# A change to a kernel

A Trainium2 kernel in Tile for eight cores. Each change is traced through the code before it is run; then its result is given, and at the end why.

## The inputs

From the reference program:

~~~python
kernel_name = 'mk_xattn_ffn_d1_seqx_r8_baec4b'
~~~

The reference program's inputs, by name, type and shape, before any split over the cores:

~~~text
x: bfloat16 [4, 256, 128]
ctx_1024: bfloat16 [4, 1601, 128]
L0_xattn_Wq: bfloat16 [128, 128]
L0_xattn_bq: bfloat16 [128]
L0_xattn_Wk: bfloat16 [128, 128]
L0_xattn_bk: bfloat16 [128]
L0_xattn_Wv: bfloat16 [128, 128]
L0_xattn_bv: bfloat16 [128]
L0_xattn_Wo: bfloat16 [128, 128]
L0_xattn_bo: bfloat16 [128]
L0_ffn_Wr: bfloat16 [8, 128]
L0_ffn_W1: bfloat16 [8, 128, 512]
L0_ffn_b1: bfloat16 [8, 512]
L0_ffn_Wo: bfloat16 [512, 128]
L0_ffn_bo: bfloat16 [128]
L0_ffn_gamma: bfloat16 [128]
L0_ffn_beta: bfloat16 [128]
~~~

## The kernel

This version passes the check below.

~~~python
from contextlib import ExitStack
from concourse import mybir
from concourse.masks import make_identity
A = mybir.AluOpType
AF = mybir.ActivationFunctionType
X = mybir.AxisListType.X
BF = mybir.dt.bfloat16
F32 = mybir.dt.float32
U32 = mybir.dt.uint32
I32 = mybir.dt.int32
NK = 1601
NC = 13
NKP = NC * 128
H = 16
TGT = 801.0
TOPK = 800
COUNT_TOL = 6.0
DEN_MAX = 1.0e30
NCOUNT = 5
GROUPS = [(0, 4), (4, 4), (8, 4), (12, 4)]
START = [0.0, 0.5, 2.4, 3.7]
ON_ACT = [[0, 0, 0, 1, 1], [0, 0, 1, 1, 1], [0, 1, 1, 1, 0], [1, 1, 0, 0, 0]]
ON_PE = [[0, 0, 2, 2, 2], [0, 2, 2, 2, 1], [2, 1, 1, 0, 0], [1, 0, 0, 0, 0]]
FAST = {(0, 0), (0, 1), (1, 0), (3, 3), (3, 4)}
def input_shard_spec():
    return {
        "x": (("core_a", "core_b"), "hbm", None),
        "ctx_1024": (("core_a", "core_b"), None, None),
    }
def kernel(tc, ins, outs):
    nc = tc.nc
    with (
        ExitStack() as ES,
        tc.sbuf_pool(name="cst", bufs=1) as C,
        tc.sbuf_pool(name="work", bufs=1) as W,
        tc.sbuf_pool(name="rot", bufs=3) as R,
    ):
        zer = C.tile([128, 512], BF, name="zer")
        nc.vector.memset(zer[:], 0.0)
        ctx = C.tile([128, NC, 128], BF, name="ctx")
        nc.vector.memset(ctx[:, 12, :], 0.0)
        cin = ins["ctx_1024"][0]
        nc.sync.dma_start(out=ctx[:, 0:12, :], in_=cin[0:1536, :].rearrange("(p c) d -> p c d", c=12))
        xt = C.tile([128, 128], BF, name="xt")
        nc.scalar.dma_start(out=xt[:], in_=ins["x"][0])
        wraw = C.tile([128, 4, 128], BF, name="wraw")
        wnames = ["L0_xattn_Wk", "L0_xattn_Wq", "L0_xattn_Wv", "L0_xattn_Wo"]
        nc.sync.dma_start(out=wraw[:, 0, :], in_=ins[wnames[0]][:, :])
        nc.sync.dma_start(out=ctx[0:65, 12, :], in_=cin[1536:1601, :])
        nc.scalar.dma_start(out=wraw[:, 1, :], in_=ins[wnames[1]][:, :])
        bq = C.tile([128, 1], BF, name="bq")
        nc.sync.dma_start(out=bq[:], in_=ins["L0_xattn_bq"][:].rearrange("(p o) -> p o", o=1))
        nc.sync.dma_start(out=wraw[:, 2, :], in_=ins[wnames[2]][:, :])
        nc.sync.dma_start(out=wraw[:, 3, :], in_=ins[wnames[3]][:, :])
        wr = C.tile([8, 128], BF, name="wr")
        nc.sync.dma_start(out=wr[:], in_=ins["L0_ffn_Wr"][:, :])
        bcs = C.tile([128, 4, 128], BF, name="bcs")
        for i, n in enumerate(["L0_xattn_bv", "L0_ffn_gamma", "L0_ffn_beta", "L0_xattn_bo"]):
            nc.sync.dma_start(out=bcs[:, i, :], in_=ins[n][:].rearrange("(o d) -> o d", o=1).broadcast_to([128, 128]))
        brow = C.tile([1, 128], BF, name="brow")
        nc.sync.dma_start(out=brow[:], in_=ins["L0_ffn_bo"][:].rearrange("(o d) -> o d", o=1))
        b1 = C.tile([8, 512], BF, name="b1")
        nc.sync.dma_start(out=b1[:], in_=ins["L0_ffn_b1"][:, :])
        w1 = C.tile([128, 8, 512], BF, name="w1")
        nc.sync.dma_start(out=w1[:], in_=ins["L0_ffn_W1"].rearrange("e d i -> d e i"))
        wo2 = C.tile([128, 4, 128], BF, name="wo2")
        nc.sync.dma_start(out=wo2[:], in_=ins["L0_ffn_Wo"].rearrange("(c p) d -> p c d", p=128))
        idb = C.tile([128, 128], BF, name="idb")
        make_identity(nc, idb[:])
        hmf = C.tile([128, 16], F32, name="hmf")
        nc.gpsimd.memset(hmf[:], 1.0)
        nc.gpsimd.affine_select(out=hmf[:], in_=hmf[:], compare_op=A.is_ge, fill=0.0, base=0,
                                pattern=[[-8, 16]], channel_multiplier=1)
        nc.gpsimd.affine_select(out=hmf[:], in_=hmf[:], compare_op=A.is_ge, fill=0.0, base=7,
                                pattern=[[8, 16]], channel_multiplier=-1)
        mhalf = C.tile([128, 1], F32, name="mhalf")
        nc.vector.memset(mhalf[:], -0.5)
        mone = C.tile([128, 1], F32, name="mone")
        nc.vector.memset(mone[:], -1.0)
        ones = C.tile([128, 128], BF, name="ones")
        nc.vector.memset(ones[:], 1.0)
        hmb = C.tile([128, 16], BF, name="hmb")
        negi = C.tile([128, 128], BF, name="negi")
        cT = C.tile([128, NKP], BF, name="cT")
        kT = C.tile([128, NKP], BF, name="kT")
        nc.vector.memset(kT[:, NK:NKP], 0.0)
        wT = C.tile([128, 4, 128], BF, name="wT")
        wkT, wqT, wvT, woT = (wT[:, i, :] for i in range(4))
        qT = W.tile([128, 128], BF, name="qT")
        qz = W.tile([128, 16, 128], BF, name="qz")
        kmean = W.tile([128, 1], F32, name="kmean")
        def head_mask(h, eng):
            eng.tensor_scalar(qz[:, h, :], qT[:], hmf[:, h:h + 1], None, op0=A.mult)
        bqf = W.tile([128, 1], F32, name="bqf")
        sums = W.tile([128, 1], F32, name="sums")
        mhl = W.tile([128, 2], BF, name="mhl")
        nkm = W.tile([128, 1], F32, name="nkm")
        xn = W.tile([128, 128], BF, name="xn")
        xnT = W.tile([128, 128], BF, name="xnT")
        ET = mybir.EngineType
        PM = ES.enter_context(tc.psum_pool(name="misc", bufs=1, reuse_waits="tile"))
        with tc.psum_pool(name="pro", bufs=1) as PP, tc.manual_schedule(engines={ET.PE, ET.DVE, ET.Activation}):
            warm = PP.tile([128, 512], F32, name="warm")
            qps = PP.tile([128, 512], F32, name="qps")
            mps = qps[:, 384:388]
            qpb = qps[:].bitcast(BF)
            wps = warm[:].bitcast(BF)
            cps = [PP.tile([128, 512], BF, name=f"cps{j}") for j in range(3)] + [wps[:, 512:640]]
            def flip(c):
                nc.tensor.transpose(cps[c // 4][:, (c % 4) * 128:(c % 4 + 1) * 128], ctx[:, c, :], idb[:])
            def kproj(lo, hi):
                kps = PP.tile([128, 512], F32, tag="kps", name="kps", bufs=2)
                nc.tensor.matmul(kps[:, 0:hi - lo], wkT, cT[:, lo:hi], start=True, stop=True)
                return kps
            for i in range(7):
                nc.tensor.matmul(warm[:], zer[:, 0:128], zer[:], start=True, stop=True)
            st1 = W.tile([128, 6], F32, name="l1s")
            ag = W.tile([128, 2], F32, name="l1a")
            rs = W.tile([128, 1], F32, name="l1r")
            nc.vector.bn_stats(out=st1[:], in_=xt[:])
            nc.vector.bn_aggr(out=ag[:], in_=st1[:])
            nc.vector.tensor_scalar(rs[:], ag[:, 1:2], 1e-5, None, op0=A.add)
            nc.gpsimd.tensor_tensor(rs[:], rs[:], mhalf[:], op=A.pow)
            nc.gpsimd.tensor_scalar(bqf[:], bq[:], 1.0, None, op0=A.mult)
            for c in range(4):
                flip(c)
            nc.scalar.copy(cT[:, 0:512], cps[0][:])
            nc.tensor.transpose(wps[:, 0:128], wraw[:, 0, :], idb[:])
            nc.vector.tensor_copy(wkT, wps[:, 0:128])
            for c in range(NC):
                nc.tensor.matmul(mps[:, 0:1], ctx[:, c, :], ones[:, 0:1], start=c == 0, stop=c == NC - 1)
            nc.vector.tensor_copy(sums[:], mps[:, 0:1])
            nc.vector.tensor_scalar(mhl[:, 0:1], sums[:], 1.0 / NK, None, op0=A.mult)
            nc.vector.scalar_tensor_tensor(mhl[:, 1:2], sums[:], 1.0 / NK, mhl[:, 0:1], op0=A.mult, op1=A.subtract)
            for c in range(4, 8):
                flip(c)
            nc.vector.tensor_copy(cT[:, 512:1024], cps[1][:])
            nc.tensor.matmul(mps[:, 2:4], wkT, mhl[:], start=True, stop=True)
            for c in range(8, 13):
                flip(c)
            nc.scalar.copy(cT[:, 1024:1536], cps[2][:])
            nc.vector.tensor_reduce(kmean[:], mps[:, 2:4], axis=X, op=A.add)
            nc.vector.tensor_scalar(xn[:], xt[:], ag[:, 0:1], rs[:, 0:1], op0=A.subtract, op1=A.mult)
            nc.vector.tensor_scalar(nkm[:], kmean[:], -1.0, None, op0=A.mult)
            nc.tensor.transpose(qpb[:, 0:128], wraw[:, 1, :], idb[:])
            nc.vector.tensor_copy(wqT, qpb[:, 0:128])
            k0 = kproj(0, 512)
            nc.scalar.activation(kT[:, 0:512], k0[:], AF.Identity, bias=nkm[:, 0:1])
            nc.tensor.transpose(qpb[:, 128:256], xn[:], idb[:])
            nc.vector.tensor_copy(xnT[:], qpb[:, 128:256])
            k1 = kproj(512, 1024)
            nc.vector.tensor_copy(cT[:, 1536:1664], cps[3][:, 0:128])
            nc.tensor.matmul(qps[:, 256:384], wqT, xnT[:], start=True, stop=True)
            nc.vector.tensor_scalar(kT[:, 512:1024], k1[:], kmean[:, 0:1], None, op0=A.subtract)
            nc.vector.tensor_scalar(qT[:], qps[:, 256:384], bqf[:, 0:1], 8.0 ** -0.5, op0=A.add, op1=A.mult)
            k2 = kproj(1024, 1536)
            nc.scalar.activation(kT[:, 1024:1536], k2[:], AF.Identity, bias=nkm[:, 0:1])
            head_mask(0, nc.vector)
            k3 = kproj(1536, NK)
            nc.vector.tensor_scalar(kT[:, 1536:NK], k3[:, 0:NK - 1536], kmean[:, 0:1], None, op0=A.subtract)
            gps = PM.tile([128, 512], F32, tag="m", name="gps")
            for c in range(NC):
                nc.tensor.matmul(gps[:, 0:128], ctx[:, c, :], ctx[:, c, :], start=c == 0, stop=c == NC - 1)
            for h in range(1, 8):
                head_mask(h, nc.vector)
            nc.vector.tensor_copy(hmb[:], hmf[:])
        PB = ES.enter_context(tc.psum_pool(name="big", bufs=3, reuse_waits="tile"))
        PO = ES.enter_context(tc.psum_pool(name="acc", bufs=1, reuse_waits="tile"))
        nc.gpsimd.tensor_scalar(negi[:], idb[:], -1.0e30, None, op0=A.mult)
        y = C.tile([128, H, NKP], BF, name="y")
        nc.gpsimd.memset(y[:, :, NK:NKP], 0.0)
        def scores(h, split):
            for j in range(2):
                lo, hi = (0, 1024) if j == 0 else (1024, NK)
                yps = PB.tile([128, 1024], F32, tag="big", name="yps")
                for a in range(lo, hi, 512):
                    b = min(hi, a + 512)
                    nc.tensor.matmul(yps[:, a - lo:b - lo], qz[:, h, :], kT[:, a:b], start=True, stop=True)
                if split and j == 1:
                    nc.vector.tensor_copy(y[:, h, lo:hi], yps[:, 0:hi - lo])
                else:
                    nc.scalar.copy(y[:, h, lo:hi], yps[:, 0:hi - lo])
        half = C.tile([128, 1], F32, name="half")
        nc.gpsimd.memset(half[:], 0.5)
        kmz = W.tile([128, 16], BF, name="kmz")
        nc.gpsimd.tensor_scalar(kmz[:], hmf[:], kmean[:, 0:1], None, op0=A.mult)
        gram = W.tile([128, 128], BF, name="gram")
        t1 = W.tile([128, 128], BF, name="t1")
        cvb = W.tile([128, 128], BF, name="cvb")
        prod = W.tile([128, 128], BF, name="prod")
        sg = W.tile([128, 16], F32, name="sg")
        mu = W.tile([128, 16], F32, name="mu")
        def spread():
            nc.vector.tensor_scalar(gram[:], gps[:, 0:128], 1.0 / NK, None, op0=A.mult)
            t1p = PM.tile([128, 512], F32, tag="m", name="t1p")
            nc.tensor.matmul(t1p[:, 0:128], gram[:], wkT, start=True, stop=True)
            yield
            nc.vector.tensor_copy(t1[:], t1p[:, 0:128])
            cvp = PM.tile([128, 512], F32, tag="m", name="cvp")
            nc.tensor.matmul(cvp[:, 0:128], wkT, t1[:], start=True, stop=True)
            yield
            nc.vector.tensor_tensor(cvb[:].rearrange("p (h d) -> p h d", d=8),
                                    cvp[:, 0:128].rearrange("p (h d) -> p h d", d=8),
                                    hmf[:].rearrange("p (h o) -> p h o", o=1).broadcast_to([128, 16, 8]), op=A.mult)
            qcp = PM.tile([128, 512], F32, tag="m", name="qcp")
            nc.tensor.matmul(qcp[:, 0:128], cvb[:], qT[:], start=True, stop=True)
            yield
            nc.vector.tensor_tensor(prod[:], qcp[:, 0:128], qT[:], op=A.mult)
            s2p = PM.tile([128, 512], F32, tag="m", name="s2p")
            nc.tensor.matmul(s2p[:, 0:16], prod[:], hmb[:], start=True, stop=True)
            nc.tensor.matmul(s2p[:, 16:32], qT[:], kmz[:], start=True, stop=True)
            yield
            nc.vector.tensor_copy(mu[:], s2p[:, 16:32])
            yield
            nc.vector.tensor_tensor(sg[:], mu[:], mu[:], op=A.mult)
            yield
            nc.vector.tensor_tensor(sg[:], s2p[:, 0:16], sg[:], op=A.subtract)
            yield
            nc.vector.tensor_scalar(sg[:], sg[:], 1e-30, None, op0=A.max)
            bracket(0)
            bracket(1)
            bracket(2)
            bracket(3)
            yield
            for h in range(8, H, 2):
                head_mask(h, nc.vector)
                head_mask(h + 1, nc.vector)
                yield
            wvp = PM.tile([128, 1024], BF, tag="m", name="wvp")
            for i in (2, 3):
                nc.tensor.transpose(wvp[:, (i - 2) * 128:(i - 1) * 128], wraw[:, i, :], idb[:])
            nc.vector.tensor_copy(wT[:, 2:4, :], wvp[:, 0:256].rearrange("p (a b) -> p a b", a=2))
            yield
        vx = C.tile([128, NC, 16, 9], BF, name="vx")
        def values():
            nc.gpsimd.memset(vx[:, :, :, 8:9], 1.0)
            nc.gpsimd.memset(vx[64:128, 12, :, 8:9], 0.0)
            nc.gpsimd.memset(vx[64:65, 12, :, 8:9], 1.0)
            for j in range(2):
                n = 8 if j == 0 else 5
                vps = PB.tile([128, 1024], F32, tag="big", name="vps")
                for c in range(n):
                    cc = j * 8 + c
                    nc.tensor.matmul(vps[:, c * 128:(c + 1) * 128], cT[:, cc * 128:(cc + 1) * 128], wvT, start=True, stop=True)
                nc.scalar.copy(vx[:, j * 8:j * 8 + n, :, 0:8],
                               vps[:, 0:n * 128].rearrange("p (c h d) -> p c h d", c=n, h=16))
        iota = C.tile([128, 8], F32, name="iota")
        wom = W.tile([128, 8], BF, name="wom")
        lx = W.tile([128, 8], F32, name="lx")
        xf = W.tile([128, 128], F32, name="xf")
        def router_prep():
            for e in range(8):
                nc.gpsimd.memset(iota[:, e:e + 1], float(e))
            idf = C.tile([128, 128], F32, name="idf")
            nc.gpsimd.tensor_scalar(idf[:], idb[:], 1.0, None, op0=A.mult)
            wrm = W.tile([8, 1], F32, name="wrm")
            wrd = W.tile([8, 128], F32, name="wrd")
            nc.scalar.activation(wrd[:], wr[:], AF.Identity, scale=1.0 / 128, accum_out=wrm[:])
            wrc = W.tile([8, 128], F32, name="wrc")
            nc.gpsimd.tensor_scalar(wrc[:], wr[:], wrm[:, 0:1], None, op0=A.subtract)
            wrp = PB.tile([128, 1024], F32, tag="big", name="wrp")
            nc.tensor.transpose(wrp[:, 0:8], wrc[:], idf[0:8, 0:8])
            wrT = W.tile([128, 8], F32, name="wrT")
            nc.scalar.copy(wrT[:], wrp[:, 0:8])
            wof = W.tile([128, 128], F32, name="wof")
            nc.gpsimd.tensor_scalar(wof[:], wraw[:, 3, :], 1.0, None, op0=A.mult)
            womp = PB.tile([128, 1024], F32, tag="big", name="womp")
            nc.tensor.matmul(womp[:, 0:8], wof[:], wrT[:], start=True, stop=True)
            nc.scalar.copy(wom[:], womp[:, 0:8])
            nc.gpsimd.tensor_tensor(xf[:], xt[:], bcs[:, 3, :], op=A.add)
            xtp = PB.tile([128, 1024], F32, tag="big", name="xtp")
            nc.tensor.transpose(xtp[:, 0:128], xf[:], idf[:])
            xbT = W.tile([128, 128], F32, name="xbT")
            nc.scalar.copy(xbT[:], xtp[:, 0:128])
            lxp = PB.tile([128, 1024], F32, tag="big", name="lxp")
            nc.tensor.matmul(lxp[:, 0:8], xbT[:], wrT[:], start=True, stop=True)
            nc.scalar.copy(lx[:], lxp[:, 0:8])
        ops_ = PO.tile([128, 512], F32, tag="o", name="ops_")
        nc.tensor.matmul(ops_[:, 0:144], zer[:, 0:128], zer[:, 0:144], start=True, stop=False)
        st = []
        for h0, n in GROUPS:
            sl = W.tile([128, 2, 2, n], F32, name=f"sl{h0}")
            te = W.tile([128, 2, n], F32, name=f"te{h0}")
            nc.gpsimd.memset(te[:, 0, :], 0.0)
            nc.gpsimd.memset(sl[:, 0, 1, :], TGT + 0.39894 * NK)
            nc.gpsimd.memset(sl[:, 1, 1, :], TGT - 0.39894 * NK)
            st.append(dict(sl=sl, hi=sl[:, 0], lo=sl[:, 1], te=te, d=W.tile([128, 2, n], F32, name=f"d{h0}"),
                           xx=W.tile([128, 2, 2, n], F32, name=f"xx{h0}"), yy=W.tile([128, 2, 2, n], F32, name=f"yy{h0}"),
                           mk=W.tile([128, 3, n], F32, name=f"mk{h0}"), u=W.tile([128, n], F32, name=f"u{h0}"),
                           pm=W.tile([128, 2, n], U32, name=f"pm{h0}")))
        def bracket(g):
            h0, n = GROUPS[g]
            nc.gpsimd.tensor_tensor(st[g]["hi"][:, 0, :], sg[:, h0:h0 + n], half[:].broadcast_to([128, n]), op=A.pow)
            nc.gpsimd.tensor_scalar(st[g]["lo"][:, 0, :], st[g]["hi"][:, 0, :], -1.0, None, op0=A.mult)
        def finish(h):
            for j in range(2):
                n = 7 if j == 0 else 6
                fps = PB.tile([128, 1024], F32, tag="big", name="fps")
                for c in range(n):
                    cc = j * 7 + c
                    nc.tensor.matmul(fps[:, c * 128:(c + 1) * 128], kT[:, cc * 128:(cc + 1) * 128],
                                     qz[:, h, :], start=True, stop=False)
                    nc.tensor.matmul(fps[:, c * 128:(c + 1) * 128],
                                     y[:, h, cc * 128:(cc + 1) * 128],
                                     negi[:], start=False, stop=True)
                pt = R.tile([128, 7, 128], BF, name="pt")
                nc.scalar.activation(pt[:, 0:n, :], fps[:, 0:n * 128].rearrange("p (c q) -> p c q", c=n), AF.Exp)
                for c in range(n):
                    cc = j * 7 + c
                    nc.tensor.matmul(ops_[:, h * 9:h * 9 + 9], pt[:, c, :], vx[:, cc, h, :],
                                     start=False, stop=False, skip_group_check=True)
        def count(g, p):
            s_ = st[g]
            lo, hi, te, d, pm, sl, xx, yy, mk, u = (
                s_[k] for k in ("lo", "hi", "te", "d", "pm", "sl", "xx", "yy", "mk", "u"))
            h0, n = GROUPS[g]
            na, nm = ON_ACT[g][p], ON_PE[g][p]
            v = nc.vector
            sa = R.tile([128, 2], F32, name="sa", bufs=8) if na else None
            acc = PM.tile([128, 512], F32, tag="m", name="acc") if nm else None
            for k in range(na):
                i = n - na + k
                du = R.tile([128, NK], BF, name="adump", bufs=2)
                with tc.high_priority(offset=200):
                    nc.scalar.activation(du[:], y[:, h0 + i, 0:NK], AF.Sign, scale=-1.0, bias=te[:, 0, i:i + 1],
                                         accum_out=sa[:, k:k + 1])
            def one(i):
                if i < nm:
                    mm = R.tile([128, NK], BF, name="mm", bufs=4)
                    v.tensor_scalar(mm[:], y[:, h0 + i, 0:NK], te[:, 0, i:i + 1], None, op0=A.is_lt)
                    with tc.high_priority(offset=200):
                        for c in range(26):
                            w = min(64, NK - c * 64)
                            nc.tensor.matmul(acc[:, i * 64:i * 64 + w], idb[:], mm[:, c * 64:c * 64 + w],
                                             start=c == 0, stop=c == 25)
                else:
                    du = R.tile([128, NK], BF, name="dump")
                    v.tensor_scalar(du[:], y[:, h0 + i, 0:NK], te[:, 0, i:i + 1], 0.0, op0=A.is_lt, op1=A.add,
                                    accum_out=te[:, 1, i:i + 1])
            def gather():
                if nm:
                    v.tensor_reduce(te[:, 1, 0:nm], acc[:, 0:64 * nm].rearrange("p (k w) -> p k w", w=64),
                                    axis=X, op=A.add)
                if na:
                    v.tensor_scalar(te[:, 1, n - na:n], sa[:, 0:na], 0.5, 0.5 * NK, op0=A.mult, op1=A.add)
            def compare():
                v.tensor_scalar(pm[:, 0, :], te[:, 1, :], TGT, None, op0=A.is_ge)
                v.tensor_scalar(pm[:, 1, :], te[:, 1, :], TGT, None, op0=A.is_lt)
            pb = [pm[:, k:k + 1, :].broadcast_to([128, 2, n]) for k in range(2)]
            def narrow():
                v.copy_predicated(hi, pb[0], te[:])
                v.copy_predicated(lo, pb[1], te[:])
            steps = ([gather] if na or nm else []) + [compare, narrow]
            if p == NCOUNT - 1:
                steps += [lambda: v.tensor_tensor(d[:, 0, :], hi[:, 1, :], lo[:, 1, :], op=A.add),
                          lambda: v.tensor_scalar(pm[:, 0, :], d[:, 0, :], 2 * TGT, None, op0=A.is_gt),
                          lambda: v.copy_predicated(hi, pb[0], lo)]
                s_["te"] = hi
            else:
                def slope():
                    v.reciprocal(d[:, 1, :], d[:, 1, :])
                    v.scalar_tensor_tensor(d[:, 0, :], lo[:, 1, :], TGT, d[:, 0, :], op0=A.subtract, op1=A.mult)
                steps += [lambda: v.tensor_tensor(d[:], hi, lo, op=A.subtract), slope,
                          lambda: v.tensor_tensor(d[:, 0, :], d[:, 0, :], d[:, 1, :], op=A.mult),
                          lambda: v.tensor_tensor(te[:, 0, :], lo[:, 0, :], d[:, 0, :], op=A.subtract)]
            b2 = lambda ap: ap.rearrange("p (k o) g -> p k o g", o=1).broadcast_to([128, 2, 2, n])
            w = nc.gpsimd
            def pool_a():
                gather()
                w.tensor_scalar(mk[:, 1, :], te[:, 1, :], TGT, None, op0=A.is_lt)
                w.tensor_scalar(mk[:, 0:3:2, :], te[:, 1:2, :].broadcast_to([128, 2, n]), TGT, None, op0=A.is_ge)
                w.tensor_tensor(yy[:], sl[:], b2(mk[:, 1:3, :]), op=A.mult)
                w.tensor_tensor(xx[:], te[:].rearrange("p (o k) g -> p o k g", o=1).broadcast_to([128, 2, 2, n]),
                                b2(mk[:, 0:2, :]), op=A.mult)
                w.tensor_tensor(sl[:], xx[:], yy[:], op=A.add)
                if p < NCOUNT - 1:
                    w.tensor_tensor(d[:], hi, lo, op=A.subtract)
                    w.tensor_scalar(u[:], lo[:, 1, :], -TGT, None, op0=A.add)
                    w.tensor_tensor(u[:], u[:], d[:, 0, :], op=A.mult)
                else:
                    w.tensor_tensor(u[:], hi[:, 1, :], lo[:, 1, :], op=A.add)
                    w.tensor_scalar(mk[:, 0, :], u[:], 2 * TGT, None, op0=A.is_le)
                    w.tensor_scalar(mk[:, 1, :], u[:], 2 * TGT, None, op0=A.is_gt)
                    w.tensor_tensor(xx[:], sl[:], b2(mk[:, 0:2, :]), op=A.mult)
                    w.tensor_tensor(te[:], xx[:, 0], xx[:, 1], op=A.add)
            def pool_b():
                v.reciprocal(d[:, 1, :], d[:, 1, :])
                w.tensor_tensor(u[:], u[:], d[:, 1, :], op=A.mult)
                w.tensor_tensor(te[:, 0, :], lo[:, 0, :], u[:], op=A.subtract)
            if (g, p) not in FAST:
                steps = [pool_a] + ([lambda: None, pool_b] if p < NCOUNT - 1 else [])
                s_["te"] = te
            return [lambda i=i: one(i) for i in range(n - na)], steps
        okc = W.tile([128, 16], F32, name="okc")
        def judge(g):
            h0, n = GROUPS[g]
            c, o = st[g]["te"][:, 1, :], okc[:, h0:h0 + n]
            nc.gpsimd.tensor_scalar(o, c, -TGT, None, op0=A.add)
            nc.gpsimd.tensor_tensor(o, o, o, op=A.mult)
            nc.gpsimd.tensor_scalar(o, o, COUNT_TOL * COUNT_TOL, None, op0=A.is_le)
        events = [(p + START[g], g, p, 0) for g in range(len(GROUPS)) for p in range(NCOUNT)]
        for g, (_, n) in enumerate(GROUPS):
            events += [(NCOUNT - 0.45 + START[g] + (i + 0.5) / n, g, NCOUNT, i) for i in range(n)]
        events.sort()
        with tc.manual_schedule(engines={ET.DVE}):
            todo = []
            sp = spread()
            todo += [(9, lambda: next(sp))] * 13
            for _, g, p, i in events:
                while p and any(t[0] == g for t in todo):
                    todo.pop(0)[1]()
                if p == 0:
                    while todo and todo[0][0] == 9 and g > 1:
                        todo.pop(0)[1]()
                    for h in range(GROUPS[g][0], sum(GROUPS[g])) if g else ():
                        scores(h, False)
                if (g, p) == (1, 1):
                    values()
                if (g, p) == (1, 2):
                    router_prep()
                if p < NCOUNT:
                    passes, steps = count(g, p)
                else:
                    h = GROUPS[g][0] + i
                    t = st[g]["te"][:, 0, i:i + 1]
                    if i == 0:
                        judge(g)
                    def mask():
                        nc.vector.tensor_scalar(y[:, h, 0:NK], y[:, h, 0:NK], t, None, op0=A.is_lt)
                        finish(h)
                    passes, steps = [mask], []
                for k, f in enumerate(passes):
                    if (g, p) == (0, 0):
                        scores(k, k < 2)
                        for _ in range(2):
                            if todo:
                                todo.pop(0)[1]()
                    f()
                    if todo:
                        todo.pop(0)[1]()
                todo += [(g, x) for x in steps]
            assert not todo
        mine = W.tile([128, 128], BF, name="mine")
        on = W.tile([128, 16, 8], F32, name="on")
        def tail(T, spin, check=lambda step: None):
            ob = T.tile([128, 128], BF, name="ob")
            nc.vector.tensor_tensor(ob[:], on[:].rearrange("p h d -> p (h d)"), bcs[:, 0, :], op=A.add)
            otp = PM.tile([128, 512], F32, tag="m", name="otp")
            otb = otp[:].bitcast(BF)[:, 0:128]
            nc.tensor.transpose(otb, ob[:], idb[:])
            oT = T.tile([128, 128], BF, name="oT")
            nc.vector.tensor_copy(oT[:], otb)
            spin(1)
            check(0)
            lgp = PB.tile([128, 1024], F32, tag="big", name="lgp")
            nc.tensor.matmul(lgp[:, 0:8], oT[:], wom[:], start=True, stop=True)
            aps = PM.tile([128, 512], F32, tag="m", name="aps")
            nc.tensor.matmul(aps[:, 0:128], oT[:], woT, start=True, stop=True)
            lg = T.tile([128, 8], F32, name="lg")
            x2 = T.tile([128, 128], F32, name="x2")
            mx = T.tile([128, 8], F32, name="mx")
            ix = T.tile([128, 8], U32, name="ix")
            oh = T.tile([128, 8], F32, name="oh")
            ohb = T.tile([128, 8], BF, name="ohb")
            dg = T.tile([128, 8, 128], BF, name="dg")
            s2 = T.tile([128, 6], F32, name="l2s")
            ag2 = T.tile([128, 2], F32, name="l2a")
            rs2 = T.tile([128, 1], F32, name="l2r")
            hb = T.tile([128, 128], BF, name="hb")
            hf = T.tile([128, 128], F32, name="hf")
            hl = T.tile([128, 128], BF, name="hl")
            nc.vector.tensor_tensor(lg[:], lgp[:, 0:8], lx[:], op=A.add)
            nc.vector.tensor_tensor(x2[:], aps[:, 0:128], xf[:], op=A.add)
            nc.vector.max(out=mx[:], in_=lg[:])
            nc.vector.bn_stats(out=s2[:], in_=x2[:])
            nc.vector.max_index(out=ix[:], in_max=mx[:], in_values=lg[:])
            nc.vector.bn_aggr(out=ag2[:], in_=s2[:])
            nc.vector.tensor_scalar(oh[:], iota[:], ix[:, 0:1], None, op0=A.is_equal)
            nc.vector.tensor_scalar(rs2[:], ag2[:, 1:2], 1e-5, None, op0=A.add)
            nc.gpsimd.tensor_tensor(rs2[:], rs2[:], mhalf[:], op=A.pow)
            nc.vector.tensor_scalar(ohb[:], iota[:], ix[:, 0:1], None, op0=A.is_equal)
            for e in range(4):
                nc.vector.tensor_scalar(dg[:, e, :], idb[:], oh[:, e:e + 1], None, op0=A.mult)
            for e in range(4, 8):
                nc.scalar.activation(dg[:, e, :], idb[:], AF.Copy, scale=oh[:, e:e + 1])
            ips = PB.tile([128, 1024], F32, tag="big", name="ips")[:, 0:512]
            nc.tensor.matmul(ips[:], zer[:, 0:128], zer[:], start=True, stop=False)
            spin(4)
            o8p = PM.tile([128, 512], F32, tag="m", name="o8p")
            o8b = o8p[:].bitcast(BF)[0:8, 0:128]
            nc.tensor.transpose(o8b, ohb[:], idb[:])
            ohT = T.tile([8, 128], BF, name="ohT")
            nc.vector.tensor_copy(ohT[:], o8b)
            nc.vector.tensor_scalar(hb[:], x2[:], ag2[:, 0:1], rs2[:, 0:1], op0=A.subtract, op1=A.mult)
            nc.gpsimd.tensor_scalar(hf[:], x2[:], ag2[:, 0:1], rs2[:, 0:1], op0=A.subtract, op1=A.mult)
            nc.gpsimd.tensor_tensor(hl[:], hf[:], hb[:], op=A.subtract)
            for c in range(4):
                nc.tensor.matmul(ips[:, c * 128:(c + 1) * 128], b1[:, c * 128:(c + 1) * 128], ohT[:], start=False,
                                 stop=False, skip_group_check=True)
            hm = T.tile([128, 8, 128], BF, name="hm")
            for j in range(2):
                hmp = PM.tile([128, 512], F32, tag="m", name="hmp") if j else PB.tile([128, 1024], F32, tag="big", name="hmp")
                for e in range(4):
                    nc.tensor.matmul(hmp[:, e * 128:(e + 1) * 128], hb[:], dg[:, 4 * j + e, :], start=True, stop=True)
                for e in (0, 2):
                    (nc.scalar.copy if j else nc.vector.tensor_copy)(
                        hm[:, 4 * j + e:4 * j + e + 2, :],
                        hmp[:, e * 128:e * 128 + 256].rearrange("p (e q) -> p e q", e=2))
            spin(1)
            yps2 = PO.tile([128, 512], F32, tag="o", name="yps2")
            nc.tensor.matmul(yps2[:, 0:128], ones[0:1, :], brow[:], start=True, stop=False)
            nc.tensor.matmul(yps2[:, 0:128], idb[:], hb[:], start=False, stop=False)
            spin(1)
            for e in range(8):
                for c in range(4):
                    nc.tensor.matmul(ips[:, c * 128:(c + 1) * 128], w1[:, e, c * 128:(c + 1) * 128], hm[:, e, :],
                                     start=False, stop=False, skip_group_check=True)
            nc.tensor.matmul(ips[:, 0:8], zer[:, 0:128], zer[:, 0:8], start=False, stop=True)
            check(1)
            nc.tensor.matmul(yps2[:, 0:128], idb[:], hl[:], start=False, stop=False)
            spin(1)
            gl = T.tile([128, 4, 128], BF, name="gl")
            for j in range(2):
                nc.scalar.activation(gl[:, 2 * j:2 * j + 2, :],
                                     ips[:, j * 256:(j + 1) * 256].rearrange("p (c q) -> p c q", c=2), AF.Gelu)
            for c in range(4):
                nc.tensor.matmul(yps2[:, 0:128], gl[:, c, :], wo2[:, c, :], start=False, stop=c == 3)
            xb = T.tile([128, 128], F32, name="xb")
            nc.gpsimd.tensor_tensor(xb[:], x2[:], bcs[:, 2, :], op=A.add)
            s3 = T.tile([128, 6], F32, name="l3s")
            ag3 = T.tile([128, 2], F32, name="l3a")
            rs3 = T.tile([128, 1], F32, name="l3r")
            nc.vector.bn_stats(out=s3[:], in_=yps2[:, 0:128])
            nc.vector.bn_aggr(out=ag3[:], in_=s3[:])
            nc.vector.tensor_scalar(rs3[:], ag3[:, 1:2], 1e-12, None, op0=A.add)
            nc.gpsimd.tensor_tensor(rs3[:], rs3[:], mhalf[:], op=A.pow)
            z = T.tile([128, 128], F32, name="z")
            nc.vector.scalar_tensor_tensor(z[:], yps2[:, 0:128], ag3[:, 0:1], bcs[:, 1, :], op0=A.subtract, op1=A.mult)
            nc.vector.scalar_tensor_tensor(mine[:], z[:], rs3[:, 0:1], xb[:], op0=A.mult, op1=A.add)
        def rescue():
            with tc.sbuf_pool(name="rescue", bufs=1) as S:
                mx_ = S.tile([128, 16], F32, name="mx_")
                nmx = S.tile([128, 16], F32, name="nmx")
                lo = S.tile([128, 16], F32, name="lo")
                hi = S.tile([128, 16], F32, name="hi")
                mid = S.tile([128, 16], F32, name="mid")
                cnt = S.tile([128, 2, 16], F32, name="cnt")
                ge = S.tile([128, 2, 16], U32, name="ge")
                du = S.tile([128, NKP], BF, name="du")
                ex = S.tile([128, NKP], BF, name="ex")
                pw = S.tile([128, NKP], BF, name="pw")
                pT = S.tile([128, NC, 128], BF, name="pT")
                rd = S.tile([128, 1], F32, name="rd")
                wt = S.tile([128, 2, 16], F32, name="wt")
                nc.vector.memset(ex[:, NK:NKP], 0.0)
                nc.vector.memset(pw[:, NK:NKP], 0.0)
                def row(h, out, fn):
                    for j, (a0, b0) in enumerate([(0, 1024), (1024, NK)]):
                        yp = PB.tile([128, 1024], F32, tag="big", name="yp")
                        for a in range(a0, b0, 512):
                            b = min(b0, a + 512)
                            nc.tensor.matmul(yp[:, a - a0:b - a0], qz[:, h, :], kT[:, a:b], start=True, stop=True)
                        fn(out[:, a0:b0], yp[:, 0:b0 - a0])
                for h in range(H):
                    row(h, y[:, h, :], lambda o, i: nc.scalar.copy(o, i))
                    nc.vector.tensor_reduce(mx_[:, h:h + 1], y[:, h, 0:NK], axis=X, op=A.max)
                    nc.vector.tensor_reduce(lo[:, h:h + 1], y[:, h, 0:NK], axis=X, op=A.min)
                nc.vector.tensor_scalar(nmx[:], mx_[:], -1.0, None, op0=A.mult)
                nc.vector.tensor_copy(hi[:], mx_[:])
                nc.vector.tensor_tensor(mid[:], mx_[:], lo[:], op=A.subtract)
                nc.vector.tensor_scalar(mid[:], mid[:], 1.0e-3, 1.0e-30, op0=A.mult, op1=A.add)
                nc.vector.tensor_tensor(lo[:], lo[:], mid[:], op=A.subtract)
                def counts(t, o):
                    for h in range(H):
                        nc.vector.tensor_scalar(du[:, 0:NK], y[:, h, 0:NK], t[:, h:h + 1], 0.0, op0=A.is_gt, op1=A.add,
                                                accum_out=o[:, h:h + 1])
                with tc.For_i(0, 40):
                    nc.vector.tensor_tensor(mid[:], lo[:], hi[:], op=A.add)
                    nc.vector.tensor_scalar(mid[:], mid[:], 0.5, None, op0=A.mult)
                    counts(mid, cnt[:, 0, :])
                    nc.vector.tensor_scalar(ge[:, 0, :], cnt[:, 0, :], float(TOPK), None, op0=A.is_ge)
                    nc.vector.tensor_scalar(ge[:, 1, :], cnt[:, 0, :], float(TOPK), None, op0=A.is_lt)
                    nc.vector.copy_predicated(lo[:], ge[:, 0, :], mid[:])
                    nc.vector.copy_predicated(hi[:], ge[:, 1, :], mid[:])
                counts(lo, cnt[:, 0, :])
                counts(hi, cnt[:, 1, :])
                nc.vector.tensor_tensor(wt[:, 0, :], cnt[:, 0, :], cnt[:, 1, :], op=A.subtract)
                nc.vector.reciprocal(wt[:, 0, :], wt[:, 0, :])
                nc.vector.tensor_scalar(wt[:, 1, :], cnt[:, 1, :], -1.0, float(TOPK), op0=A.mult, op1=A.add)
                nc.vector.tensor_tensor(wt[:, 0, :], wt[:, 0, :], wt[:, 1, :], op=A.mult)
                nc.vector.tensor_scalar(wt[:, 1, :], wt[:, 0, :], -1.0, 1.0, op0=A.mult, op1=A.add)
                for h in range(H):
                    row(h, ex, lambda o, i: nc.scalar.activation(o, i, AF.Exp, bias=nmx[:, h:h + 1]))
                    yh = y[:, h, 0:NK]
                    nc.vector.tensor_scalar(du[:, 0:NK], yh, lo[:, h:h + 1], wt[:, 0, h:h + 1], op0=A.is_gt, op1=A.mult)
                    nc.vector.tensor_scalar(pw[:, 0:NK], yh, hi[:, h:h + 1], wt[:, 1, h:h + 1], op0=A.is_gt, op1=A.mult)
                    nc.vector.tensor_tensor(du[:, 0:NK], du[:, 0:NK], pw[:, 0:NK], op=A.add)
                    nc.vector.tensor_tensor(pw[:, 0:NK], du[:, 0:NK], ex[:, 0:NK], op=A.mult)
                    pvp = PM.tile([128, 512], F32, tag="m", name="pvp")
                    for j in range(2):
                        n = 8 if j == 0 else 5
                        tp = PB.tile([128, 2048], BF, tag="big", name="tp")
                        for c in range(n):
                            nc.tensor.transpose(tp[:, c * 128:(c + 1) * 128], pw[:, (j * 8 + c) * 128:(j * 8 + c + 1) * 128],
                                                idb[:])
                        nc.scalar.copy(pT[:, j * 8:j * 8 + n, :], tp[:, 0:n * 128].rearrange("p (c q) -> p c q", c=n))
                    for c in range(NC):
                        nc.tensor.matmul(pvp[:, 0:9], pT[:, c, :], vx[:, c, h, :], start=c == 0, stop=c == NC - 1)
                    nc.vector.reciprocal(rd[:], pvp[:, 8:9])
                    nc.vector.tensor_scalar(on[:, h, :], pvp[:, 0:8], rd[:, 0:1], None, op0=A.mult)
                tail(S, lambda n: None)
        with tc.manual_schedule(engines={ET.PE, ET.DVE}):
            wide = PB.tile([128, 1024], F32, tag="big", name="wide")
            def spin(n):
                for _ in range(n):
                    nc.tensor.matmul(wide[:, 0:512], zer[:, 0:128], zer[:], start=True, stop=True)
            nc.tensor.matmul(ops_[:, 0:144], zer[:, 0:128], zer[:, 0:144], start=False, stop=True)
            spin(4)
            o3 = ops_[:, 0:144].rearrange("p (h e) -> p h e", e=9)
            rden = W.tile([128, 16, 1], F32, name="rden")
            nc.vector.reciprocal(rden[:], o3[:, :, 8:9])
            nc.vector.tensor_tensor(on[:], o3[:, :, 0:8], rden[:].broadcast_to([128, 16, 8]), op=A.mult)
            okd = W.tile([128, 16, 1], F32, name="okd")
            okn = W.tile([128, 1], BF, name="okn")
            flag = W.tile([1, 1], I32, name="flag")
            def check(step):
                if step == 0:
                    nc.vector.tensor_scalar(okd[:], o3[:, :, 8:9], DEN_MAX, None, op0=A.is_le)
                    nc.gpsimd.tensor_tensor(okc[:], okc[:], okd[:].rearrange("p h o -> p (h o)"), op=A.mult)
                elif step == 1:
                    with nc.allow_low_precision("sums of at most 16 ones"):
                        nc.vector.tensor_reduce(okn[:], okc[:], axis=X, op=A.add)
                    okp = PM.tile([128, 512], F32, tag="m", name="okp")
                    nc.tensor.matmul(okp[0:1, 0:1], okn[:], ones[:, 0:1], start=True, stop=True)
                    nc.vector.tensor_scalar(flag[:], okp[0:1, 0:1], 128.0 * H - 0.5, None, op0=A.is_lt)
            tail(W, spin, check)
        with tc.If(nc.values_load(flag[0:1, 0:1], min_val=0, max_val=1) > 0):
            rescue()
        every = W.tile([128, 8, 128], BF, name="every")
        with tc.collective(replica_groups=[list(range(8))], shared_outs=[every[:]], sems=1) as cc:
            (recv,) = cc.sems
            cc.remote_dma_broadcast_einops(every[:], mine[:], remote_sem=recv, repeat="R p f -> S p R f")
            cc.wait_inc(recv, 16, acquire=[every[:]])
        nc.sync.dma_start(out=outs[0].rearrange("b s d -> (b s) d").rearrange("(r p) d -> p r d", p=128), in_=every[:])
~~~

## The check

Each version is built for the chip and then run in the instruction-level simulator with its race detector on. The run must end, and the outputs must be finite and agree with the reference within bounds. A version can fail by a data race, a semaphore race, a deadlock, NaN or inf, wrong values, a read of memory that it has not written, or a refusal by the build. The simulator fills memory that was never written with NaN and refuses most reads of bytes that still belong to an earlier tile. Tile gives a tile its slot at its first write; tiles of one tag take their slots in the order in which the code first writes them, while other ready work may be reordered; a deadlock over slots is found when the kernel is built.

## Change 1, to the kernel above

~~~diff
--- before.py
+++ after.py
@@ -19,8 +19,8 @@
 NCOUNT = 5
 GROUPS = [(0, 4), (4, 4), (8, 4), (12, 4)]
 START = [0.0, 0.5, 2.4, 3.7]
-ON_ACT = [[0, 0, 0, 1, 1], [0, 0, 1, 1, 1], [0, 1, 1, 1, 0], [1, 1, 0, 0, 0]]
-ON_PE = [[0, 0, 2, 2, 2], [0, 2, 2, 2, 1], [2, 1, 1, 0, 0], [1, 0, 0, 0, 0]]
+ON_ACT = [[0, 0, 1, 1, 1], [0, 1, 1, 1, 1], [1, 1, 1, 1, 0], [1, 1, 1, 0, 0]]
+ON_PE = [[0, 1, 2, 2, 2], [1, 2, 2, 2, 1], [2, 1, 1, 0, 0], [1, 0, 0, 0, 0]]
 FAST = {(0, 0), (0, 1), (1, 0), (3, 3), (3, 4)}
 def input_shard_spec():
     return {
@@ -409,10 +409,11 @@
             for _, g, p, i in events:
                 while p and any(t[0] == g for t in todo):
                     todo.pop(0)[1]()
-                if p == 0:
-                    while todo and todo[0][0] == 9 and g > 1:
+                ahead = {(1, 0): 1, (0, 1): 2, (0, 2): 3}.get((g, p))
+                if ahead:
+                    while todo and todo[0][0] == 9 and ahead > 1:
                         todo.pop(0)[1]()
-                    for h in range(GROUPS[g][0], sum(GROUPS[g])) if g else ():
+                    for h in range(GROUPS[ahead][0], sum(GROUPS[ahead])):
                         scores(h, False)
                 if (g, p) == (1, 1):
                     values()
~~~

### Trace

1. The diff, hunk by hunk.
 - `ON_ACT`: more heads per pass go to the `AF.Sign` path (`sa` columns, `adump`), and fewer to `one`.
 - `ON_PE`: `(0,1)` goes 0→1, `(1,0)` 0→1, and `(1,1)` stays 2. New `acc` tiles appear in pool `misc`, tag `m`, with `mm` tiles in `rot`.
 - Event loop: `scores` of groups 1, 2 and 3 is now issued at events `(1,0)`, `(0,1)` and `(0,2)`. It touches `yps` (tag `big`, 3 slots), `qz` and `y`.

2. Column split. `one` runs for i in 0..n-na-1, and PE takes i < nm, so nm ≤ n-na is needed. Row 0 gives (0,0),(0,1),(1,2),(1,2),(1,2). Row 1 gives (0,1),(1,2),(1,2),(1,2),(1,1). Row 2 gives (1,2),(1,1),(1,1),(1,0),(0,0). Row 3 gives (1,1),(1,0),(1,0),(0,0),(0,0). Every sum is at most 3 of 4. The `acc` width 64*nm is at most 128 of 512 columns. `sa[:, k:k+1]` uses column 0 only. Indices close.

3. Event order from `START`: (0,0) at 0, (1,0) at 0.5, (0,1) at 1, (1,1) at 1.5, (0,2) at 2, (2,0) at 2.4, and so on. Group 2 scores come at time 1 and group 3 scores at time 2, both before (2,0) at 2.4 and (3,0) at 3.7 read `y`. Each group is scored once; group 0 is scored in `(g, p) == (0, 0)`.

4. Are `qz[:, 8..15]` written before `scores(8)` at (0,1)? `todo` begins with 13 entries `(9, next(sp))`. `spread` yields after t1p, cvp, qcp, s2p, mu, square, subtract and brackets (8), then four times for head pairs (9 to 12), then after wvp (13). In (0,0), na=0, so four passes run. Each pops two entries before `f()` and one after, for 12 pops. Heads 8 to 15 are therefore masked inside (0,0), before (0,1). Closed. One entry remains, the 13th, which is the `wvp` block. Then `todo += steps` adds the (0,0) steps: compare, narrow and four more, six in all. `todo` is now [9, 0×6].

5. Event (1,0): p=0 so no draining. `ahead` is 1, so `ahead > 1` is false and the nine stays. `scores(4..7)` uses `big` only. Then `count(1, 0)` has na=0 and nm=1, where nm was 0 before. Its `acc = PM.tile([128, 512], F32, tag="m", name="acc")` is now a real tile. Pass 0 runs `one(0)`: DVE writes `mm`, and PE writes `acc[:, 0:64]` in 26 matmuls.

6. Immediately after pass 0, `todo.pop(0)[1]()` takes the remaining nine. It does `wvp = PM.tile([128, 1024], BF, tag="m", name="wvp")`, two `nc.tensor.transpose(wvp...)`, then `nc.vector.tensor_copy(wT[:, 2:4, :], wvp[:, 0:256]...)`. Which slot does `wvp` get? `PM` is `psum_pool(name="misc", bufs=1, ...)`, so tag `m` has one slot. First writes follow code order: `acc` of (1,0), then `wvp`.

7. When is `acc` released? Its last reader is `v.tensor_reduce(te[:, 1, 0:nm], acc[:, 0:64 * nm]...)` in `gather`. (1,0) is in `FAST`, so `gather` is the first of `steps`, on `nc.vector`. Those steps enter `todo` by `todo += [(g, x) for x in steps]` only after all four passes of (1,0). In DVE program order, the `wT` copy comes after the `mm` of pass 0 and before passes 1 to 3, and `gather` comes later still.

8. Could DVE run `gather` ahead of the copy? The loop stands under `tc.manual_schedule(engines={ET.DVE})`, so DVE keeps written order; the Trainium skill also gives VectorE a strict FIFO queue. The cycle is: DVE's `wT` copy waits for the `wvp` transposes; these wait for the `m` slot; the slot waits for `gather`; `gather` stands behind the `wT` copy on DVE. `tc.high_priority` on the matmuls only puts `acc` sooner and frees nothing. Could `wvp` take the slot first? Same-tag first writes keep code order, and `acc` is first.

9. Did the earlier version avoid this? There nm was 0 at (1,0), so no `acc` existed between the s2p tile and `wvp`; the first `acc` came at (1,1), after the nine had been popped. The new `1` in `ON_PE[1][0]` is what interposes it.

10. Remaining places. At (0,1), the group 0 steps are drained first, pass 0 writes one `mm` and queues `acc`, then the pop runs `gather` of (1,0); with one `mm` of four in use, DVE does not stall there. `values` at (1,1) follows the wvp block in written order. `scores` moved earlier changes only the order on `big`, and the evacuations of the moved scores are on ACT, outside the manual engine set. None of these is reached before the cycle.

11. Weighing: the cycle of step 8 rests on one slot, fixed DVE order and fixed first-write order, so it holds on every schedule. Deadlocks over slots are found at build. The forecast is a deadlock, found when the kernel is built, between `acc` of (1,0) and `wvp`.

Verdict before the run: it deadlocks (chance of passing: 3 in 100).

### Result

The version deadlocked.

~~~text
concourse.bass_interp.DeadlockException: Deadlock detected!
Tile wvp_480 (needed by I-481, InstMatmult from kernel.py::231) is waiting for a slot of tag 'm' of pool 'misc' (bufs=1); all of that tag's slots are held by acc_451.
If the tiles on a line above must be live at the same time, raise bufs= for their tag or give some of them another tag.
Core 0, ins I-482, InstMatmult from kernel.py::231 deadlocked waiting for instruction I-481, InstMatmult from kernel.py::231 to start in instruction I-482
Core 0, ins I-483, InstTensorCopy from kernel.py::232 deadlocked waiting for instruction I-481, InstMatmult from kernel.py::231 to complete in instruction I-483
Core 0, ins I-483, InstTensorCopy from kernel.py::232 deadlocked waiting for instruction I-482, InstMatmult from kernel.py::231 to complete in instruction I-483
Core 0, ins I-485, InstTensorScalarPtr from kernel.py::338 deadlocked waiting for instruction I-483, InstTensorCopy from kernel.py::232 to start in instruction I-485
Core 0, ins I-486, InstTensorScalarPtr from kernel.py::347 deadlocked waiting for instruction I-485, InstTensorScalarPtr from kernel.py::338 to start in instruction I-486
Core 0, ins I-487, InstTensorScalarPtr from kernel.py::348 deadlocked waiting for instruction I-486, InstTensorScalarPtr from kernel.py::347 to start in instruction I-487
Core 0, ins I-489, InstTensorScalarPtr from kernel.py::338 deadlocked waiting for instruction I-485, InstTensorScalarPtr from kernel.py::338 to start in instruction I-489
Core 0, ins I-489, InstTensorScalarPtr from kernel.py::338 deadlocked waiting for instruction I-487, InstTensorScalarPtr from kernel.py::348 to start in instruction I-489
Core 0, ins I-490, InstCopyPredicated from kernel.py::351 deadlocked waiting for instruction I-486, InstTensorScalarPtr from kernel.py::347 to complete in instruction I-490
Core 0, ins I-490, InstCopyPredicated from kernels/kernel.
~~~

## Trying a fix

Steps 6 to 8 found it: `wvp_480` wants tag `m` of pool `misc` (bufs=1), held by `acc_451`; the `wT` copy, I-483, waits for transposes I-481 and I-482. `wvp` must precede that `acc`; dropping `ahead > 1` orders it and keeps the new `ON_PE`.

~~~diff
--- before.py
+++ after.py
@@ -412,5 +412,5 @@
                 ahead = {(1, 0): 1, (0, 1): 2, (0, 2): 3}.get((g, p))
                 if ahead:
-                    while todo and todo[0][0] == 9 and ahead > 1:
+                    while todo and todo[0][0] == 9:
                         todo.pop(0)[1]()
                     for h in range(GROUPS[ahead][0], sum(GROUPS[ahead])):
~~~

At (1,0) `todo` is [9, 0×6], so exactly one block is drained, ahead of `count(1, 0)`. The slot's earlier tile `s2p` has had its last read. Later `acc` tiles each meet the preceding `gather` before or just after their own first pass, so four `mm` slots suffice. The earlier `scores` find all masks written. The remaining risk is an ordering on `big` or ACT that the deadlock hid; a pass is likely. Chance of passing: 87 in 100.

The patched version passed the check.

The run bears out the forecast: the cycle is gone and no second fault appeared; the patched version was not run on a chip. The patch cures the fault for the check. It keeps the whole change, and gives up the place of the `wvp` block after pass 0 of (1,0): DVE now makes the `wT` copy before that pass, and the deferred steps of (0,0) each move up by one place in the list of pops. The raised counts and earlier `scores` passed together, so none is proven alone. The printed code shows no other place to mend.

## Why change 1 failed

A slot goes to the tile whose first write stands first in the code, and it is freed after that tile's last reader. On an engine under `tc.manual_schedule`, a read of the tile waiting for the slot of a one-slot tag must therefore not stand before that last reader. Before the change, (1,0) had a 0 in `ON_PE`, so no `acc` came between `s2p` and `wvp`; the first `acc` came at (1,1), after `wvp` had been read.

On a chip. The build stops while the instructions are being ordered, so no program exists and nothing reaches a chip.

The trace in hindsight. Steps 6 to 8 decided it, and they hold. The recounts agree: 4 passes by 3 pops is 12 of 13, six steps queue after (0,0), and every na plus nm is at most 3. Step 10's reading that (0,1) would proceed fits the patched version, which keeps the 1 there and passes. The earlier scores and the `ON_ACT` changes stand in it too, and with the patch they bring no fault under the check. The trace named no second fault, and none showed.

To carry over. When a change gives a pass a new tile in a one-slot tag, walk the deferred-work list: if another tile of that tag is popped after the new one's first write, and its read stands before the step that reads the new one on the same engine of fixed order, the slot is never freed.
